# A change to a kernel

A Trainium2 kernel in raw Bass. Each change is traced through the code before it is run; then its result is given, and at the end why.

## The inputs

The reference program's inputs, by name, type and shape:

~~~text
x: float32 [16, 128, 128]
ctx_1024: float32 [16, 77, 128]
mask_Bx1x1xS2_ik0: int32 [16, 1, 1, 77]
L0_xattn_Wq: float32 [128, 128]
L0_xattn_bq: float32 [128]
L0_xattn_Wk: float32 [128, 128]
L0_xattn_bk: float32 [128]
L0_xattn_Wv: float32 [128, 128]
L0_xattn_bv: float32 [128]
L0_xattn_Wo: float32 [128, 128]
L0_xattn_bo: float32 [128]
L0_ffn_centroids: float32 [8, 128]
L0_ffn_ln_g: float32 [8, 128]
L0_ffn_ln_b: float32 [8, 128]
L0_ffn_w1: float32 [8, 512, 128]
L0_ffn_b1: float32 [8, 512]
L0_ffn_w2: float32 [8, 128, 512]
L0_ffn_b2: float32 [8, 128]
L1_xattn_Wq: float32 [128, 128]
L1_xattn_Wk: float32 [128, 128]
L1_xattn_Wv: float32 [128, 128]
L1_xattn_gru_wih: float32 [384, 128]
L1_xattn_gru_whh: float32 [384, 128]
L1_xattn_gru_bih: float32 [384]
L1_xattn_gru_bhh: float32 [384]
L1_xattn_slot_norm_w: float32 [128]
L1_xattn_input_norm_w: float32 [128]
L1_ffn_Wg: float32 [128, 8]
L1_ffn_bg: float32 [8]
L1_ffn_W1: float32 [8, 128, 512]
L1_ffn_b1: float32 [8, 512]
L1_ffn_W2: float32 [8, 512, 128]
L1_ffn_b2: float32 [8, 128]
~~~

## The kernel

This version passes the check below. Parts that the changes do not touch are left out, as marked.

~~~python
from contextlib import ExitStack
import numpy as np
import concourse.bass as bass
from concourse import mybir
F32 = mybir.dt.float32
BF16 = mybir.dt.bfloat16
I32 = mybir.dt.int32
ALU = mybir.AluOpType
ACT = mybir.ActivationFunctionType
X = mybir.AxisListType.X
P = 128
B, S, D = 16, 128, 128
M = 77
H, HD = 16, 8
HV = HD + 1
E, F = 8, 512
FC = F // P
TILES = B * S // P + E - 1
HEAD_GROUPS = ((0, 6), (6, 5), (11, 5))
# ... lines 20 to 32 left out
G = GROUP * S
# ... lines 34 to 36 left out
SLOT_STEPS = ITERS * NG
R_BV, R_BO, R_BG = 0, 128, 256
R_ALL = 264
def need(eng, sem, count):
    if not (isinstance(count, int) and count <= 0):
        eng.wait_ge(sem, count)
def skewed(eng, first, main, last, step):
    lo, hi = main
    for t in range(first, lo):
        step(t, t % 2)
    with eng.Fori(0, (hi - lo) // 2) as i:
        for k in range(2):
            step(i * 2 + (lo + k), (lo + k) % 2)
    for t in range(hi, last + 1):
        step(t, t % 2)
# ... lines 52 to 60 left out
def build(nc, a, out):
    with ExitStack() as ctx:
        def sb(name, shape, dt=F32):
            return ctx.enter_context(nc.sbuf_tensor(name, shape, dt))
        first = ExitStack()
        second = ExitStack()
        def sb1(name, shape, dt=F32):
            return first.enter_context(nc.sbuf_tensor(name, shape, dt))
        def sb2(name, shape, dt=F32):
            return second.enter_context(nc.sbuf_tensor(name, shape, dt))
        def sem(name):
            return ctx.enter_context(nc.semaphore(name))
        bank = [ctx.enter_context(nc.psum_tensor(f"bank{i}", [P, 512], F32)) for i in range(8)]
# ... lines 74 to 78 left out
        gates = sb("gates", [P, 2, E])
        negp = sb("negp", [3, 1])
        ones3 = sb("ones3", [3, P], BF16)
# ... lines 82 to 84 left out
        ctx_ms = sb("ctx_ms", [M, B])
        ctx_ln = sb("ctx_ln", [M, B])
        ctx_r = sb("ctx_r", [M, B])
# ... lines 88 to 94 stand in the diff
        def pair(name, shape, dt=F32):
            return [sb(f"{name}{i}", shape, dt) for i in range(2)]
        xh_all = sb("xh_all", [P, B, D])
        res_all = sb("res_all", [P, B, D])
        aff_all = sb("aff_all", [P, B, E])
# ... lines 100 to 116 left out
        tile_e = sb("tile_e", [P, TILES])
        tile_tab = sb("tile_tab", [P, TILES], I32)
        share = sb("share", [P, B])
# ... lines 120 to 126 stand in the diff
        bias3 = sb("bias3", [3, E * EB], BF16)
        att = pair("att", [M + 1, G])
        ones_f = sb("ones_f", [P, P])
        brz = sb("brz", [P, 2])
        bhn = sb("bhn", [P, 1])
        def pair1(name, shape, dt=F32):
            return [sb1(f"{name}{i}", shape, dt) for i in range(2)]
# ... lines 134 to 146 stand in the diff
        mv = pair1("mv", [P, 2])
        lnv = pair1("lnv", [P, 1])
        rstd = pair1("rstd", [P, 1])
        xn = pair1("xn", [P, D])
        xnT = pair1("xnT", [P, S])
        qT = pair1("qT", [P, S])
        xbo = pair1("xbo", [P, D])
        kblk = pair1("kblk", [P, H, M])
        smax = pair1("smax", [P, H])
        probs = pair1("probs", [P, H, M])
        pT = pair1("pT", [M, 4, S])
        rden = pair1("rden", [P, H])
        o_sb = pair1("o_sb", [P, D])
        oT = pair1("oT", [P, S])
        x1 = pair1("x1", [P, D])
        st1 = pair1("st1", [P, 6])
        mv1 = pair1("mv1", [P, 2])
        lnv1 = pair1("lnv1", [P, 1])
        rstd1 = pair1("rstd1", [P, 1])
        xin = pair1("xin", [P, D])
        st2 = pair1("st2", [P, 6])
        mv2 = pair1("mv2", [P, 2])
        lnv2 = pair1("lnv2", [P, 1])
        rstd2 = pair1("rstd2", [P, 1])
        xinT = pair1("xinT", [P, S])
# ... lines 172 to 174 left out
        tile_rows = sb2("tile_rows", [P, TILES, D])
        xt, xtT, hid, hidT = ([sb2(f"{n}{i}", shape) for i in range(2)] for n, shape in (("xt", [P, D]), ("xtT", [P, P]), ("hid", [P, F]), ("hidT", [P, FC, P])))
# ... lines 177 to 206 left out
        ld_const, ld_rows, ld_x, ld_ctx, ld_w1 = sem("ld_const"), sem("ld_rows"), sem("ld_x"), sem("ld_ctx"), sem("ld_w1")
        ld_ctxT = [sem("ld_ctxT0"), sem("ld_ctxT1")]
        memset_ready = sem("memset_ready")
        mask_ready, neg_ready, kproj, kT_ready, kT_mask = (sem(n) for n in ("mask_ready", "neg_ready", "kproj", "kT_ready", "kT_mask"))
        small_ready, abproj, ab_ready = sem("small_ready"), sem("abproj"), sem("ab_ready")
        ctxsq_ready, ctxms_ready, ctxln_ready, ctxr_ready = (sem(n) for n in ("ctxsq_ready", "ctxms_ready", "ctxln_ready", "ctxr_ready"))
        cproj, v_ready, vw_ready, kq_ready, kqT_done, kqT_ready = (sem(n) for n in ("cproj", "v_ready", "vw_ready", "kq_ready", "kqT_done", "kqT_ready"))
        lnx_st, lnx_mv, lnx_ln, lnx_r, xn_ready = (sem(n) for n in ("lnx_st", "lnx_mv", "lnx_ln", "lnx_r", "xn_ready"))
        xbo_ready, kblk_ready = sem("xbo_ready"), sem("kblk_ready")
        xnT_done, xnT_ready, q_done, q_ready = (sem(n) for n in ("xnT_done", "xnT_ready", "q_done", "q_ready"))
        s_done, max_ready, sub_ready, exp_ready = (sem(n) for n in ("s_done", "max_ready", "sub_ready", "exp_ready"))
        pT_done, pT_ready, pv_done = sem("pT_done"), sem("pT_ready"), sem("pv_done")
        rden_ready, o_ready, oT_done, oT_ready, wo_done = (sem(n) for n in ("rden_ready", "o_ready", "oT_done", "oT_ready", "wo_done"))
        x1_ready, st1_ready, mv1_ready, ln1_ready, r1_ready, xin_ready = (sem(n) for n in ("x1_ready", "st1_ready", "mv1_ready", "ln1_ready", "r1_ready", "xin_ready"))
        st2_ready, mv2_ready, ln2_ready, r2_ready, xh_ready = (sem(n) for n in ("st2_ready", "mv2_ready", "ln2_ready", "r2_ready", "xh_ready"))
        res_ready, xinT_done, xinT_ready, aff_done, aff_ready = (sem(n) for n in ("res_ready", "xinT_done", "xinT_ready", "aff_done", "aff_ready"))
        stored = sem("stored")
        consts2_ready, zeroed = sem("consts2_ready"), sem("zeroed")
# ... lines 225 to 227 left out
                self.scatter0, self.gather0 = 16 * B * l, 16 * GROUP * l
        layers = [Layer(0), Layer(1)]
        (chain, onehot_ready, rank_done, total_done, pos_ready, tab_ready, share_in, share_exp, share_ready,
# ... lines 231 to 237 stand in the diff
        h_ready, sq_ready, ss_done, rs_chain, diag_ready, rb_done, hs_ready = (
            sem(n) for n in ("h_ready", "sq_ready", "ss_done", "rs_chain", "diag_ready", "rb_done", "hs_ready"))
        c_done, cmax_ready, csub_ready, cexp_ready, rsq_ready, crec_ready, att_ready = (
            sem(n) for n in ("c_done", "cmax_ready", "csub_ready", "cexp_ready", "rsq_ready", "crec_ready", "att_ready"))
        asum_done, arec_ready, attn_ready, gh_done, gx_done = (sem(n) for n in ("asum_done", "arec_ready", "attn_ready", "gh_done", "gx_done"))
        hnb_ready, tr_ready, tz_ready, u_ready, un_ready, nn_ready, dd_ready, e_ready = (
            sem(n) for n in ("hnb_ready", "tr_ready", "tz_ready", "u_ready", "un_ready", "nn_ready", "dd_ready", "e_ready"))
        hb_done, x3_chain, gmv3_ready, gln3_ready, gr3_ready, x3_ready, x3T_done, x3T_ready, logit_done, logit_ready = (
            sem(n) for n in ("hb_done", "x3_chain", "gmv3_ready", "gln3_ready", "gr3_ready", "x3_ready", "x3T_done", "x3T_ready", "logit_done", "logit_ready"))
        fin_chain, fin_ready = sem("fin_chain"), sem("fin_ready")
        def route_vector(dve, l):
# ... lines 249 to 256 left out
            if l == 0:
                nc.vector.tensor_scalar(share[:], amax[:], -1.0, None, ALU.mult).then_inc(share_in, 1)
            else:
                nc.vector.tensor_tensor(eg[:], aff_all[:], peak, ALU.subtract).then_inc(share_in, 1)
# ... lines 261 to 290 left out
            nc.vector.reciprocal(share[:], share[:]).then_inc(share_ready, 1)
# ... lines 292 to 318 left out
        def load_experts(sp, l):
            if l:
                sp.wait_ge(down_done, TILES)
            for half in range(2):
                lo, hi = half * E // 2, (half + 1) * E // 2
                sp.dma_start(weights[:, lo:hi, :], a[f"wf{l}"][:, lo:hi, :]).then_inc(weights_loaded, 16)
# ... lines 325 to 327 left out
        def experts_sync(sp, l):
            L = layers[l]
            sp.wait_ge(scattered, L.scatter0 + 16 * B)
            sp.dma_start(tile_rows[:, 0:EARLY, :], span(xs_dram[l], 0, EARLY)).then_inc(tiles_early, 16)
            sp.dma_start(tile_rows[:, EARLY:, :], span(xs_dram[l], EARLY, TILES)).then_inc(tiles_late, 16)
            for lo, hi in STORES:
                sp.wait_ge(y_ready, L.tile0 + hi)
                sp.dma_start(span(ys_dram[l], lo, hi), tile_rows[:, lo:hi, :]).then_inc(y_stored, 16)
        def expert_of(eng, j):
            return eng.value_load(tile_tab[0:1, bass.ds(j, 1)], min_val=0, max_val=E - 1)
        def experts_tensor(pe, l):
            L = layers[l]
            def rows_turn(j, p):
                pe.wait_ge(xt_ready, L.tile0 + (j + 1))
                nc.tensor.transpose(bank[p][:, 0:P], xt[p][:], ident).then_inc(xtT_done, 1)
            def step(j, p):
                fixed = isinstance(j, int)
                if not fixed or j < TILES:
                    e = expert_of(pe, j)
                    pe.wait_ge(xtT_ready, L.tile0 + (j + 1))
# ... lines 348 to 352 left out
                if not fixed or j >= 1:
# ... lines 354 to 357 left out
                    nc.tensor.matmul(y, ones3[:], bias3[:, bass.ds(e * EB + F, D)], start=True, stop=False)
                    for c in range(FC):
                        last = nc.tensor.matmul(y, hidT[1 - p][:, c, :],
                                                weights[:, bass.ds(e, 1), F + c * D:F + (c + 1) * D].rearrange("p o f -> p (o f)"),
                                                start=False, stop=c == FC - 1)
                    last.then_inc(down_done, 1)
                if not fixed or j < TILES:
                    pe.wait_ge(hid_ready, L.tile0 + (j + 1))
                    for c in range(FC):
                        last = nc.tensor.transpose(bank[4 + p][:, c * P:(c + 1) * P], hid[p][:, c * P:(c + 1) * P], ident)
                    last.then_inc(hidT_done, 1)
            pe.wait_ge(weights_loaded, 32 * (l + 1))
            pe.wait_ge(bias_loaded, 48 * (l + 1))
            rows_turn(0, 0)
            skewed(pe, 0, (2, 22), TILES, step)
        def experts_gpsimd(pool, l):
# ... lines 374 to 380 stand in the diff
            skewed(pool, EARLY, (EARLY, 22), TILES - 1, step)
        def experts_scalar(act, l):
            L = layers[l]
            def step(j, p):
                act.wait_ge(up_done, L.tile0 + (j + 1))
                nc.scalar.activation(hid[p][:], bank[2 + p][:], ACT.Silu if l else ACT.Relu).then_inc(hid_ready, 1)
            skewed(act, 0, (2, 22), TILES - 1, step)
        def experts_vector(dve, l):
# ... lines 389 to 399 stand in the diff
                    rows_turned(j + 1, 1 - p)
                if not fixed or j >= 1:
                    dve.wait_ge(down_done, L.tile0 + j)
                    nc.vector.tensor_copy(tile_rows[:, bass.ds(j - 1, 1), :].rearrange("p o d -> p (o d)"), bank[6 + 1 - p][:, 0:D]).then_inc(y_ready, 1)
                if not fixed or j < TILES:
                    dve.wait_ge(hidT_done, L.tile0 + (j + 1))
                    nc.vector.tensor_copy(hidT[p][:].rearrange("p c t -> p (c t)"), bank[4 + p][:]).then_inc(hidT_ready, 1)
# ... lines 407 to 413 stand in the diff
            sp.dma_start(consts[:], a["consts"]).then_inc(ld_const, 16)
            sp.dma_start(vecs[:], a["vecs"]).then_inc(ld_const, 16)
            sp.dma_start(w0[:], a["w0"]).then_inc(ld_const, 16)
            sp.dma_start(ctxT_all[:], a["ctxT_all"]).then_inc(ld_const, 16)
            sp.dma_start(x_all[:, 0:4, :], a["x"][0:4].rearrange("b s d -> s b d")).then_inc(ld_x, 16)
            sp.dma_start(w1[:], a["w1"]).then_inc(ld_w1, 16)
            sp.dma_start(gru[:], a["gru"]).then_inc(ld_w1, 16)
            sp.dma_start(gates[:], a["gates"]).then_inc(ld_w1, 16)
            sp.dma_start(x_all[:, 4:B, :], a["x"][4:B].rearrange("b s d -> s b d")).then_inc(ld_x, 16)
            def load(b, p):
                need(sp, cproj, 2 * (b - 1))
                sp.dma_start(ctxT[p][:], a["ctxT"][b:b + 1] if isinstance(b, int) else a["ctxT"][bass.ds(b, 1)]).then_inc(ld_ctxT[p], 16)
            skewed(sp, 0, (2, B), B - 1, load)
            sp.wait_ge(memset_ready, 9)
            for l in range(2):
                sp.dma_start(xs_dram[l].rearrange("(j p) d -> p j d", p=P), zero[:].unsqueeze(1).broadcast_to([P, TILES, D])).then_inc(zeroed, 16)
# ... lines 430 to 438 left out
        def _(pool):
            nc.gpsimd.memset(v_all[:], 1.0).then_inc(memset_ready, 1)
            nc.gpsimd.memset(ones3[:], 1.0).then_inc(memset_ready, 1)
# ... lines 442 to 444 left out
            nc.gpsimd.memset(ones_f[:], 1.0).then_inc(memset_ready, 1)
            nc.gpsimd.memset(ones_e[:], 1.0).then_inc(memset_ready, 1)
            nc.gpsimd.memset(zero[:], 0.0).then_inc(memset_ready, 1)
# ... lines 448 to 454 stand in the diff
            pool.wait_ge(ld_x, 32)
            def step(b, p):
                need(pool, s_done, 3 * (b - 1))
# ... lines 458 to 463 stand in the diff
                pool.wait_ge(xin_ready, b + 1)
                nc.gpsimd.tensor_tensor(res_all[:, bass.ds(b, 1), :].rearrange("p o d -> p (o d)"), x1[p][:], xin[p][:], ALU.add).then_inc(res_ready, 1)
# ... lines 466 to 474 stand in the diff
            def slot_step(s, g):
                p = g % 2
                pool.wait_ge(nn_ready, s + 1)
                nc.gpsimd.tensor_tensor(dd[p][:], hT[:, g * G:(g + 1) * G], nn[p][:], ALU.subtract).then_inc(dd_ready, 1)
            skewed_groups(pool, 0, (4, 12), SLOT_STEPS - 1, slot_step)
            pool.wait_ge(x3_ready, NG)
            scatter(pool, 1)
            experts_gpsimd(pool, 1)
            gather(pool, 1)
# ... lines 484 to 494 stand in the diff
            nc.scalar.activation(ctx_ln[:], ctx_ms[:], ACT.Ln, scale=1.0 / D, bias=eps_rms[0:M, :]).then_inc(ctxln_ready, 1)
            act.wait_ge(ctxln_ready, 1)
            nc.scalar.activation(ctx_r[:], ctx_ln[:], ACT.Exp, scale=-0.5).then_inc(ctxr_ready, 1)
            act.wait_ge(ctxr_ready, 1)
            def rstd_of(b, mv_ready, mvt, ln_t, ln_sem, r_t, r_sem):
                act.wait_ge(mv_ready, b + 1)
                nc.scalar.activation(ln_t[:], mvt[:, 1:2], ACT.Ln, bias=eps_ln[:]).then_inc(ln_sem, 1)
                act.wait_ge(ln_sem, b + 1)
                nc.scalar.activation(r_t[:], ln_t[:], ACT.Exp, scale=-0.5).then_inc(r_sem, 1)
            def context(b, p):
                act.wait_ge(cproj, 2 * b + 2)
                need(act, kqT_done, b - 1)
                nc.scalar.activation(kq[p][:], bank[2 + p][0:M, 0:D], ACT.Copy, scale=ctx_r[:, bass.ds(b, 1)]).then_inc(kq_ready, 1)
                nc.scalar.activation(vw_all[:, bass.ds(b, 1), :].rearrange("p o d -> p (o d)"), bank[2 + p][0:M, D:], ACT.Copy,
                                     scale=ctx_r[:, bass.ds(b, 1)]).then_inc(vw_ready, 1)
# ... lines 510 to 516 stand in the diff
                    act.wait_ge(xnT_done, t + 2)
                    nc.scalar.copy(xnT[1 - p][:], bank[6][:, 0:P]).then_inc(xnT_ready, 1)
                for q in range(4):
                    if not fixed or 0 <= t - 1 < B:
                        n = (t - 1) * 4 + q
                        act.wait_ge(pT_done, n + 1)
                        need(act, pv_done, n - 1)
                        nc.scalar.copy(pT[q % 2][:], bank[3 + q % 2][0:M, :].rearrange("m (i s) -> m i s", i=4)).then_inc(pT_ready, 1)
                    if q == 1 and (not fixed or 0 <= t + 1 < B):
                        act.wait_ge(q_done, t + 2)
                        need(act, s_done, 3 * t)
                        nc.scalar.activation(qT[1 - p][:], bank[6][:, P:2 * P], ACT.Identity, scale=HD ** -0.5, bias=bq[:]).then_inc(q_ready, 1)
# ... lines 529 to 542 stand in the diff
                act.wait_ge(mv_sem, g + 1)
                nc.scalar.activation(gln[:], gmv[:, :, 1:2].rearrange("p b o -> p (b o)"), ACT.Ln, bias=eps_ln[:]).then_inc(ln_sem, 1)
                act.wait_ge(ln_sem, g + 1)
                nc.scalar.activation(gr[:], gln[:], ACT.Exp, scale=-0.5).then_inc(r_sem, 1)
# ... lines 547 to 550 left out
            def slot_step(s, g):
                fixed = isinstance(s, int)
# ... lines 553 to 571 left out
            for g in range(NG):
                group_rstd(g, gmv3_ready, gln3_ready, gr3_ready)
                act.wait_ge(x3T_done, g + 1)
                nc.scalar.copy(x3T[g % 2][:], bank[4 + g][:]).then_inc(x3T_ready, 1)
# ... lines 576 to 578 left out
        def _(dve):
            dve.wait_ge(ld_ctx, 32)
# ... lines 581 to 584 left out
            nc.vector.tensor_scalar(neg3[:], mask_f[0:3, :], 0.0, negp[:], ALU.is_equal, ALU.mult).then_inc(neg_ready, 1)
            nc.vector.tensor_scalar(bq[:], vecs[:, V_BQ:V_BQ + 1], HD ** -0.5, None, ALU.mult).then_inc(small_ready, 1)
            nc.vector.tensor_copy(upper[:], consts[:, C_UPPER:C_UPPER + P]).then_inc(consts2_ready, 1)
            nc.vector.tensor_tensor(brz[:], vecs[:, V_BIH:V_BIH + 2], vecs[:, V_BHH:V_BHH + 2], ALU.add).then_inc(consts2_ready, 1)
            nc.vector.tensor_scalar(bhn[:], vecs[:, V_BHH + 2:V_BHH + 3], 0.5, None, ALU.mult).then_inc(consts2_ready, 1)
            dve.wait_ge(consts2_ready, 3)
            nc.vector.tensor_scalar(brz[:], brz[:], 0.5, None, ALU.mult).then_inc(consts2_ready, 1)
            nc.vector.tensor_scalar(wslot[:], vecs[:, V_WSLOT:V_WSLOT + 1], D ** -0.5, None, ALU.mult).then_inc(small_ready, 1)
            for c in range(3):
                lo, hi = c * 512, min((c + 1) * 512, B * M)
                dve.wait_ge(kproj, c + 1)
# ... lines 596 to 602 stand in the diff
            def context(b, p):
                dve.wait_ge(cproj, 2 * b + 1)
                if isinstance(b, int) and b == 0:
                    dve.wait_ge(memset_ready, 9)
                nc.vector.tensor_tensor(
                    v_all[:, bass.ds(b, 1), :].rearrange("m o (h c) -> m (o h) c", c=HV)[:, :, 0:HD],
                    bank[p][0:M, 0:D].rearrange("m (h c) -> m h c", c=HD),
                    rows[0:M, R_BV:R_BV + D].rearrange("m (h c) -> m h c", c=HD), ALU.add).then_inc(v_ready, 1)
                dve.wait_ge(kqT_done, b + 1)
                nc.vector.tensor_scalar(kq_all[:, bass.ds(b, 1), :].rearrange("p o m -> p (o m)"), bank[4 + p][:, 0:M], wslot[:], None,
                                        ALU.mult).then_inc(kqT_ready, 1)
            dve.wait_ge(small_ready, 2)
            dve.wait_ge(ld_bias, 32)
            left = bias_in
            for k in range(3):
                nc.vector.tensor_copy(bias_part[:, :, k, :], left[:]).then_inc(bias_split, 1)
                if k < 2:
                    dve.wait_ge(bias_split, k + 1)
                    nc.vector.tensor_tensor(bias_left[:], left[:], bias_part[:, :, k, :], ALU.subtract).then_inc(bias_chain, 1)
                    dve.wait_ge(bias_chain, k + 1)
# ... lines 623 to 684 stand in the diff
            def group_norm(g, src, chain, base_count, mv_sem, r_sem, dst, dst_sem):
                for i in range(GROUP):
                    nc.vector.bn_stats(gst[:, i, :], src[:, i, :]).then_inc(chain, 1)
                dve.wait_ge(chain, base_count + GROUP)
                for i in range(GROUP):
                    last = nc.vector.bn_aggr(gmv[:, i, :], gst[:, i, :])
                last.then_inc(mv_sem, 1)
                dve.wait_ge(mv_sem, g + 1)
                nc.vector.tensor_tensor(dst, src, gmv[:, :, 0:1].broadcast_to([P, GROUP, D]), ALU.subtract).then_inc(chain, 1)
                dve.wait_ge(chain, base_count + GROUP + 1)
                dve.wait_ge(r_sem, g + 1)
                nc.vector.tensor_tensor(dst, dst, gr[:].unsqueeze(2).broadcast_to([P, GROUP, D]), ALU.mult).then_inc(dst_sem, 1)
            for g in range(NG):
# ... lines 698 to 701 left out
                nc.vector.tensor_tensor(f_all[:, gb, :], f_all[:, gb, :], share[:, gb].unsqueeze(2).broadcast_to([P, GROUP, D]), ALU.mult).then_inc(x2_chain, 1)
                dve.wait_ge(x2_chain, K * g + 1)
                dve.wait_ge(res_ready, B)
                nc.vector.tensor_tensor(x2_all[:, gb, :], f_all[:, gb, :], res_all[:, gb, :], ALU.add).then_inc(x2_chain, 1)
# ... lines 706 to 713 left out
            def slot_step(s, g):
                fixed = isinstance(s, int)
                p = g % 2
                now = not fixed or 0 <= s < SLOT_STEPS
                before = not fixed or 0 <= s - 1 < SLOT_STEPS
                after = not fixed or s + 1 < SLOT_STEPS
                g0 = (g - 1) % NG
                h0 = hT[:, g0 * G:(g0 + 1) * G]
                if before:
                    dve.wait_ge(asum_done, s)
                    nc.vector.reciprocal(arec[1 - p][:], bank[3][0:M, :]).then_inc(arec_ready, 1)
                    dve.wait_ge(arec_ready, s)
                    nc.vector.tensor_tensor(attn[1 - p][:], att[1 - p][0:M, :], arec[1 - p][:], ALU.mult).then_inc(attn_ready, 1)
                if now:
                    dve.wait_ge(rb_done, s + 1)
                    nc.vector.tensor_tensor(hs[p][:], hT[:, g * G:(g + 1) * G], bank[1][:], ALU.mult).then_inc(hs_ready, 1)
                    dve.wait_ge(c_done, s + 1)
                    sc = bank[2][0:M, :].rearrange("m (b s) -> m b s", s=S)
                    nc.vector.tensor_reduce(cmax[p][:], sc, X, ALU.max).then_inc(cmax_ready, 1)
                    dve.wait_ge(cmax_ready, s + 1)
                    nc.vector.tensor_tensor(ex[p][:], sc, cmax[p][:].unsqueeze(2).broadcast_to([M, GROUP, S]), ALU.subtract).then_inc(csub_ready, 1)
                if after:
# ... lines 736 to 739 left out
                    nc.vector.tensor_scalar(ms[q][:], bank[0][:, 0:GROUP], 1.0 / D, RMS_EPS, ALU.mult, ALU.add).then_inc(rs_chain, 1)
# ... lines 741 to 794 left out
            for g in range(NG):
# ... lines 796 to 798 left out
                nc.vector.tensor_tensor(f_all[:, gb, :], f_all[:, gb, :], share[:, gb].unsqueeze(2).broadcast_to([P, GROUP, D]), ALU.mult).then_inc(fin_chain, 1)
                dve.wait_ge(fin_chain, g + 1)
                nc.vector.tensor_tensor(f_all[:, gb, :], f_all[:, gb, :], x2_all[:, gb, :], ALU.add).then_inc(fin_ready, 1)
        @block.tensor
        def _(pe):
            pe.wait_ge(ld_const, 64)
            for c in range(3):
                lo, hi = c * 512, min((c + 1) * 512, B * M)
                nc.tensor.matmul(bank[5 + c][:, 0:hi - lo], w0[:, 1, :], ctxT_all[:, lo:hi], start=True, stop=True).then_inc(kproj, 1)
# ... lines 808 to 811 left out
            def project(b, p):
                pe.wait_ge(ld_ctxT[p], (b - p) * 8 + 16)
                need(pe, v_ready, b - 1)
                nc.tensor.matmul(bank[p][0:M, 0:D], ctxT[p][:], w0[:, 2, :], start=True, stop=True).then_inc(cproj, 1)
                need(pe, vw_ready, b - 1)
                nc.tensor.matmul(bank[2 + p][0:M, :], ctxT[p][:], ab[:], start=True, stop=True).then_inc(cproj, 1)
            def turn(b, p):
                pe.wait_ge(kq_ready, b + 1)
                need(pe, kqT_ready, b - 1)
                nc.tensor.transpose(bank[4 + p][:, 0:M], kq[p][:], ident[0:M, 0:M]).then_inc(kqT_done, 1)
# ... lines 822 to 832 left out
            def p_turn(b, par, q):
                n = b * 4 + q
                need(pe, pT_ready, n - 1)
                for i in range(4):
                    last = nc.tensor.transpose(bank[3 + q % 2][0:M, i * S:(i + 1) * S], probs[par][:, 4 * q + i, :], ident)
                last.then_inc(pT_done, 1)
            def p_value(b, q):
                n = b * 4 + q
                pe.wait_ge(pT_ready, n + 1)
                if q == 0:
                    need(pe, o_ready, b)
                for i in range(4):
                    h = 4 * q + i
                    last = nc.tensor.matmul(bank[5][:, h * HV:(h + 1) * HV], pT[q % 2][:, i, :],
                                            v_all[:, bass.ds(b, 1), h * HV:(h + 1) * HV].rearrange("m o c -> m (o c)"), start=True, stop=True)
                last.then_inc(pv_done, 1)
            def step(t, p):
                fixed = isinstance(t, int)
# ... lines 851 to 898 stand in the diff
            pe.wait_ge(pos_ready, 1)
            experts_tensor(pe, 0)
            pe.wait_ge(y_ready, TILES)
            for g in range(NG):
                pe.wait_ge(gx_ready, g + 1)
                for i in range(GROUP):
                    last = nc.tensor.transpose(bank[4 + g][:, i * P:(i + 1) * P], gx[g % 2][:, i, :], ident)
                last.then_inc(gT_done, 1)
            def slot_step(s, g):
                fixed = isinstance(s, int)
                p = g % 2
                now = not fixed or 0 <= s < SLOT_STEPS
                before = not fixed or 0 <= s - 1 < SLOT_STEPS
                after = not fixed or s + 1 < SLOT_STEPS
# ... lines 913 to 920 left out
                if before:
                    h0 = hT[:, g0 * G:(g0 + 1) * G]
# ... lines 923 to 926 left out
                    nc.tensor.matmul(bank[6][:], gru[:, 1, 2 * D:], h0, start=True, stop=True).then_inc(gh_done, 1)
# ... lines 928 to 977 left out
def kernel(**inputs):
# ... lines 979 to 982 left out
    packed = {
# ... lines 984 to 988 left out
        "ctxT_all": i["ctx_1024"].transpose(2, 0, 1).reshape(D, B * M),
        "mask": i["mask_Bx1x1xS2_ik0"].reshape(1, B * M),
        "vecs": np.concatenate([col(i[n]) for n in (
            "L0_xattn_bq", "L0_xattn_bk", "L1_xattn_input_norm_w", "L1_xattn_slot_norm_w", "L1_xattn_gru_bih", "L1_xattn_gru_bhh")], axis=1),
        "rows": np.concatenate([i["L0_xattn_bv"], i["L0_xattn_bo"], i["L1_ffn_bg"]])[None],
        "w0": np.stack([i[f"L0_xattn_W{n}"] for n in "qkvo"], axis=1),
        "w1": np.stack([i[f"L1_xattn_W{n}"] for n in "qkv"], axis=1),
        "gru": np.stack([i["L1_xattn_gru_wih"].T, i["L1_xattn_gru_whh"].T], axis=1),
        "gates": np.stack([i["L0_ffn_centroids"].T, i["L1_ffn_Wg"]], axis=1),
    }
    def experts(up, down):
        return np.concatenate([up.transpose(1, 0, 2), down.reshape(E, FC, P, D).transpose(2, 0, 1, 3).reshape(P, E, FC * D)], axis=2)
    def biases(b1, b2):
        return np.concatenate([b1, b2], axis=1).reshape(BIAS_ROWS, P)
    packed |= {
# ... lines 1004 to 1010 stand in the diff
    for name, v in packed.items():
        v = np.ascontiguousarray(v)
        arrays[f"in_{name}"] = v
# ... lines 1014 to 1018 left out
~~~

## The check

Each version is built for the chip and then run in the instruction-level simulator with its race detector on. The run must end, and the outputs must be finite and agree with the reference within bounds. A version can fail by a data race, a semaphore race, a deadlock, NaN or inf, wrong values, a read of memory that it has not written, or a refusal by the build. The simulator fills memory that was never written with NaN and refuses most reads of bytes that still belong to an earlier tile.

## Change 1, to the kernel above

~~~diff
--- before.py
+++ after.py
@@ -88,7 +88,7 @@
         wslot = sb("wslot", [P, 1])
         bq = sb("bq", [P, 1])
         eps_ln = sb("eps_ln", [P, 1])
-        hold = sb("hold", [1, 1])
+        hold = sb("hold", [1, 3])
         eps_rms = sb("eps_rms", [P, 1])
         ident = consts[:, C_IDENT:C_IDENT + P]
         headmask = consts[:, C_HEAD:C_HEAD + H]
@@ -120,7 +120,7 @@
         eg = sb("eg", [P, B, E])
         zero = sb("zero", [P, D])
         weights = sb("weights", [P, E, W_ALL])
-        ln_gb = sb("ln_gb", [P, 2, E])
+        ln_gb = sb("ln_gb", [P, 2, E, D])
         bias_in = sb("bias_in", [BIAS_ROWS, 2, P])
         bias_left = sb("bias_left", [BIAS_ROWS, 2, P])
         bias_part = sb("bias_part", [BIAS_ROWS, 2, 3, P], BF16)
@@ -134,13 +134,12 @@
         x_all = sb1("x_all", [P, B, D])
         v_all = sb1("v_all", [M, B, H * HV])
         w0 = sb1("w0", [P, 4, D])
-        ctx_all = sb1("ctx_all", [M, B, D])
+        ctx_all, ctx_sq = res_all[0:M], xh_all[0:M]
         ctxT_all = sb1("ctxT_all", [P, B * M])
         mask_i = sb1("mask_i", [P, B * M], I32)
         mask_f = sb1("mask_f", [P, B * M])
         neg3 = sb1("neg3", [3, B * M], BF16)
         kT_all = sb1("kT_all", [P, B * M])
-        ctx_sq = sb1("ctx_sq", [M, B, D])
         ctxT = pair1("ctxT", [P, M])
         kq = pair1("kq", [M, D])
         st = pair1("st", [P, 6])
@@ -231,7 +230,7 @@
          scattered, xtT_done, xtT_ready, up_done, hid_ready, hidT_done, hidT_ready, down_done, y_ready) = (sem(n) for n in (
              "chain", "onehot_ready", "rank_done", "total_done", "pos_ready", "tab_ready", "share_in", "share_exp", "share_ready",
              "scattered", "xtT_done", "xtT_ready", "up_done", "hid_ready", "hidT_done", "hidT_ready", "down_done", "y_ready"))
-        tiles_early, tiles_late, xt_ready, y_stored, weights_loaded = sem("tiles_early"), sem("tiles_late"), sem("xt_ready"), sem("y_stored"), sem("weights_loaded")
+        tiles_early, tiles_late, xg_ready, xt_ready, y_stored, weights_loaded = sem("tiles_early"), sem("tiles_late"), sem("xg_ready"), sem("xt_ready"), sem("y_stored"), sem("weights_loaded")
         ld_bias, bias_split, bias_chain, bias_loaded = (sem(n) for n in ("ld_bias", "bias_split", "bias_chain", "bias_loaded"))
         gathered = [sem(f"gathered{g}") for g in range(NG)]
         x2_chain, gmv_ready, gln_ready, gr_ready, gx_ready, gT_done = (sem(n) for n in ("x2_chain", "gmv_ready", "gln_ready", "gr_ready", "gx_ready", "gT_done"))
@@ -374,7 +373,16 @@
             L = layers[l]
             def step(j, p):
                 need(pool, xtT_done, L.tile0 + (j - 1))
-                nc.gpsimd.tensor_copy(xt[p][:], tile_rows[:, bass.ds(j, 1), :].rearrange("p o d -> p (o d)")).then_inc(xt_ready, 1)
+                src = tile_rows[:, bass.ds(j, 1), :].rearrange("p o d -> p (o d)")
+                if l == 0:
+                    e = expert_of(pool, j)
+                    nc.gpsimd.tensor_tensor(xt[p][:], src, ln_gb[:, 0, bass.ds(e, 1), :].rearrange("p o d -> p (o d)"), ALU.mult).then_inc(xg_ready, 1)
+                    pool.wait_ge(xg_ready, j + 1)
+                    nc.gpsimd.tensor_tensor(xt[p][:], xt[p][:], ln_gb[:, 1, bass.ds(e, 1), :].rearrange("p o d -> p (o d)"), ALU.add).then_inc(xt_ready, 1)
+                else:
+                    nc.gpsimd.tensor_copy(xt[p][:], src).then_inc(xt_ready, 1)
+            if l == 0:
+                pool.wait_ge(ld_bias, 32)
             pool.wait_ge(tiles_early, 16 * (l + 1))
             skewed(pool, 0, (2, EARLY), EARLY - 1, step)
             pool.wait_ge(tiles_late, 16 * (l + 1))
@@ -389,11 +397,7 @@
             L = layers[l]
             def rows_turned(j, p):
                 dve.wait_ge(xtT_done, L.tile0 + (j + 1))
-                if l == 0:
-                    e = expert_of(dve, j)
-                    nc.vector.tensor_scalar(xtT[p][:], bank[p][:, 0:P], ln_gb[:, 0, bass.ds(e, 1)], ln_gb[:, 1, bass.ds(e, 1)], ALU.mult, ALU.add).then_inc(xtT_ready, 1)
-                else:
-                    nc.vector.tensor_copy(xtT[p][:], bank[p][:, 0:P]).then_inc(xtT_ready, 1)
+                nc.vector.tensor_copy(xtT[p][:], bank[p][:, 0:P]).then_inc(xtT_ready, 1)
             def step(j, p):
                 fixed = isinstance(j, int)
                 if not fixed or j + 1 < TILES:
@@ -407,7 +411,7 @@
             rows_turned(0, 0)
             skewed(dve, 0, (2, 22), TILES, step)
         SLOT_MAIN = (2, 10)
-        MAIN = (4, 14)
+        MAIN = (4, 12)
         block = ctx.enter_context(nc.Block())
         @block.sync
         def _(sp):
@@ -448,7 +452,7 @@
             nc.gpsimd.memset(att[0][:], ATT_EPS)
             nc.gpsimd.memset(att[1][:], ATT_EPS).then_inc(memset_ready, 1)
             pool.wait_ge(ld_ctx, 32)
-            nc.gpsimd.tensor_tensor(ctx_sq[:], ctx_all[:], ctx_all[:], ALU.mult).then_inc(ctxsq_ready, 1)
+            nc.gpsimd.tensor_tensor(ctx_sq, ctx_all, ctx_all, ALU.mult).then_inc(ctxsq_ready, 1)
             pool.wait_ge(kT_ready, 3)
             pool.wait_ge(ld_const, 64)
             pool.wait_ge(ld_rows, 32)
@@ -458,6 +462,7 @@
                 nc.gpsimd.tensor_tensor(
                     kblk[p][:], kT_all[:, bass.ds(b * M, M)].unsqueeze(1).broadcast_to([P, H, M]),
                     headmask.unsqueeze(2).broadcast_to([P, H, M]), ALU.mult).then_inc(kblk_ready, 1)
+            def with_bias(b, p):
                 need(pool, x1_ready, b - 1)
                 nc.gpsimd.tensor_tensor(xbo[p][:], x_all[:, bass.ds(b, 1), :].rearrange("p o d -> p (o d)"), rows[:, R_BO:R_BO + D], ALU.add).then_inc(xbo_ready, 1)
             def residual(b, p):
@@ -466,9 +471,11 @@
             def both(t, p):
                 if not isinstance(t, int) or t + 1 < B:
                     step(t + 1, 1 - p)
-                if not isinstance(t, int) or 0 <= t - 2:
-                    residual(t - 2, p)
-            skewed(pool, -1, MAIN, B + 1, both)
+                if not isinstance(t, int) or 0 <= t - 3 < B:
+                    residual(t - 3, 1 - p)
+                if not isinstance(t, int) or 0 <= t - 1 < B:
+                    with_bias(t - 1, 1 - p)
+            skewed(pool, -1, MAIN, B + 2, both)
             scatter(pool, 0)
             experts_gpsimd(pool, 0)
             gather(pool, 0)
@@ -484,11 +491,11 @@
         @block.scalar
         def _(act):
             act.dma_start(mask_i[:], a["mask"].partition_broadcast(P)).then_inc(ld_ctx, 16)
-            act.dma_start(ctx_all[:], a["ctx"].rearrange("b m d -> m b d")).then_inc(ld_ctx, 16)
+            act.dma_start(ctx_all, a["ctx"].rearrange("b m d -> m b d")).then_inc(ld_ctx, 16)
             act.dma_start(rows[:], a["rows"].partition_broadcast(P)).then_inc(ld_rows, 16)
             act.dma_start(negp[:], a["negp"]).then_inc(ld_rows, 16)
             act.dma_start(bias_in[:], a["biases"]).then_inc(ld_bias, 16)
-            act.dma_start(ln_gb[:], a["ln_gb"]).then_inc(ld_bias, 16)
+            act.dma_start(ln_gb[:], a["ln_gb"].partition_broadcast(P)).then_inc(ld_bias, 16)
             act.preload_act_table_set("natural_log_exp_and_others")
             act.wait_ge(memset_ready, 9)
             act.wait_ge(ctxms_ready, 1)
@@ -510,7 +517,12 @@
             skewed(act, 0, (2, B), B - 1, context)
             def step(t, p):
                 fixed = isinstance(t, int)
-                if not fixed or t - 2 >= 0:
+                if not fixed or 0 <= t - 4:
+                    act.wait_ge(xinT_done, t - 3)
+                    nc.scalar.copy(xinT[p][:], bank[7][:, 2 * P:3 * P]).then_inc(xinT_ready, 1)
+                    act.wait_ge(aff_done, t - 3)
+                    nc.scalar.copy(aff_all[:, bass.ds(t - 4, 1), :].rearrange("p o e -> p (o e)"), bank[7][:, 3 * P:3 * P + E]).then_inc(aff_ready, 1)
+                if not fixed or 0 <= t - 2 < B:
                     act.wait_ge(oT_done, t - 1)
                     nc.scalar.copy(oT[p][:], bank[7][:, 0:P]).then_inc(oT_ready, 1)
                 if not fixed or 0 <= t + 1 < B:
@@ -529,14 +541,13 @@
                 if not fixed or 0 <= t < B:
                     act.wait_ge(sub_ready, 3 * t + 3)
                     nc.scalar.activation(probs[p][:], probs[p][:], ACT.Exp).then_inc(exp_ready, 1)
-                if not fixed or t + 2 < B:
-                    rstd_of(t + 2, lnx_mv, mv[p], lnv[p], lnx_ln, rstd[p], lnx_r)
-                if not fixed or t - 2 >= 0:
+                if not fixed or 0 <= t - 2 < B:
                     rstd_of(t - 2, mv1_ready, mv1[p], lnv1[p], ln1_ready, rstd1[p], r1_ready)
-                    rstd_of(t - 2, mv2_ready, mv2[p], lnv2[p], ln2_ready, rstd2[p], r2_ready)
-                    act.wait_ge(xinT_done, t - 1)
-                    nc.scalar.copy(xinT[p][:], bank[7][:, 2 * P:3 * P]).then_inc(xinT_ready, 1)
-            skewed(act, -2, MAIN, B + 1, step)
+                if not fixed or 0 <= t - 3 < B:
+                    rstd_of(t - 3, mv2_ready, mv2[1 - p], lnv2[1 - p], ln2_ready, rstd2[1 - p], r2_ready)
+                if not fixed or t + 3 < B:
+                    rstd_of(t + 3, lnx_mv, mv[1 - p], lnv[1 - p], lnx_ln, rstd[1 - p], lnx_r)
+            skewed(act, -3, MAIN, B + 3, step)
             route_scalar(act, 0)
             experts_scalar(act, 0)
             def group_rstd(g, mv_sem, ln_sem, r_sem):
@@ -596,7 +607,7 @@
                 nc.vector.scalar_tensor_tensor(kT_all[:, lo:hi], bank[5 + c][:, 0:hi - lo], vecs[:, V_BK:V_BK + 1], mask_f[:, lo:hi],
                                                ALU.add, ALU.mult).then_inc(kT_ready, 1)
             dve.wait_ge(ctxsq_ready, 1)
-            nc.vector.tensor_reduce(ctx_ms[:], ctx_sq[:], X, ALU.add).then_inc(ctxms_ready, 1)
+            nc.vector.tensor_reduce(ctx_ms[:], ctx_sq, X, ALU.add).then_inc(ctxms_ready, 1)
             dve.wait_ge(abproj, 2)
             nc.vector.tensor_scalar(ab[:, 0:D], bank[0][:, 0:D], vecs[:, V_WIN:V_WIN + 1], None, ALU.mult).then_inc(ab_ready, 1)
             nc.vector.tensor_scalar(ab[:, D:], bank[1][:, 0:GATES], vecs[:, V_WIN:V_WIN + 1], None, ALU.mult).then_inc(ab_ready, 1)
@@ -623,62 +634,78 @@
                     left = bias_left
             dve.wait_ge(ld_x, 32)
             skewed(dve, 0, (2, B), B - 1, context)
-            def stats(b, src, st_t, st_sem, mv_t, mv_sem):
-                nc.vector.bn_stats(st_t[:], src).then_inc(st_sem, 1)
-                dve.wait_ge(st_sem, b + 1)
-                nc.vector.memset(hold[:], 0.0)
-                nc.vector.bn_aggr(mv_t[:], st_t[:]).then_inc(mv_sem, 1)
+            def normalise(dst, src, mv_t, r_t, ready):
+                nc.vector.tensor_scalar(dst, src, mv_t[:, 0:1], r_t[:], ALU.subtract, ALU.mult).then_inc(ready, 1)
+            def row(t, b):
+                return t[:, bass.ds(b, 1), :].rearrange("p o d -> p (o d)")
             def step(t, p):
                 fixed = isinstance(t, int)
+                if not fixed or t + 3 < B:
+                    nc.vector.bn_stats(st[1 - p][:], row(x_all, t + 3)).then_inc(lnx_st, 1)
+                if not fixed or 0 <= t - 2 < B:
+                    b = t - 2
+                    acc = bank[5][:, 0:H * HV].rearrange("p (h c) -> p h c", c=HV)
+                    dve.wait_ge(pv_done, 4 * b + 4)
+                    nc.vector.reciprocal(rden[p][:], acc[:, :, HD:HV].rearrange("p h c -> p (h c)")).then_inc(rden_ready, 1)
+                if not fixed or t + 3 < B:
+                    dve.wait_ge(lnx_st, t + 4)
+                    nc.vector.memset(hold[:, 0:1], 0.0)
+                    nc.vector.bn_aggr(mv[1 - p][:], st[1 - p][:]).then_inc(lnx_mv, 1)
+                if not fixed or 0 <= t - 2 < B:
+                    dve.wait_ge(rden_ready, b + 1)
+                    need(dve, oT_done, b - 1)
+                    nc.vector.tensor_tensor(o_sb[p][:].rearrange("p (h c) -> p h c", c=HD), acc[:, :, 0:HD],
+                                            rden[p][:].unsqueeze(2).broadcast_to([P, H, HD]), ALU.mult).then_inc(o_ready, 1)
+                if not fixed or 0 <= t - 4:
+                    dve.wait_ge(r2_ready, t - 3)
+                    normalise(row(xh_all, t - 4), xin[p][:], mv2[p], rstd2[p], xh_ready)
+                if not fixed or 0 <= t + 2 < B:
+                    dve.wait_ge(lnx_r, t + 3)
+                    need(dve, xnT_done, t + 1)
+                    normalise(xn[p][:], row(x_all, t + 2), mv[p], rstd[p], xn_ready)
                 if not fixed or 0 <= t < B:
-                    for g, (h0, n) in enumerate(HEAD_GROUPS):
-                        src = bank[g][:, 0:n * M].rearrange("p (h m) -> p h m", m=M)
+                    def scores(g):
+                        h0, n = HEAD_GROUPS[g]
+                        return bank[g][:, 0:n * M].rearrange("p (h m) -> p h m", m=M), smax[p][:, h0:h0 + n], probs[p][:, h0:h0 + n, :], n
+                    def largest(g):
+                        src, top, _, n = scores(g)
                         dve.wait_ge(s_done, 3 * t + g + 1)
-                        nc.vector.tensor_reduce(smax[p][:, h0:h0 + n], src, X, ALU.max).then_inc(max_ready, 1)
+                        nc.vector.tensor_reduce(top, src, X, ALU.max).then_inc(max_ready, 1)
+                    def less(g):
+                        src, top, dst, n = scores(g)
                         dve.wait_ge(max_ready, 3 * t + g + 1)
                         need(dve, pT_done, 4 * (t - 1))
-                        nc.vector.tensor_tensor(probs[p][:, h0:h0 + n, :], src, smax[p][:, h0:h0 + n].unsqueeze(2).broadcast_to([P, n, M]),
-                                                ALU.subtract).then_inc(sub_ready, 1)
-                if not fixed or t + 2 < B:
-                    b = t + 2
-                    stats(b, x_all[:, bass.ds(b, 1), :].rearrange("p o d -> p (o d)"), st[p], lnx_st, mv[p], lnx_mv)
-                if not fixed or t - 2 >= 0:
+                        nc.vector.tensor_tensor(dst, src, top.unsqueeze(2).broadcast_to([P, n, M]), ALU.subtract).then_inc(sub_ready, 1)
+                    largest(0)
+                    less(0)
+                    largest(1)
+                    less(1)
+                    largest(2)
+                    less(2)
+                if not fixed or 0 <= t - 2 < B:
                     b = t - 2
                     dve.wait_ge(wo_done, b + 1)
                     dve.wait_ge(xbo_ready, b + 1)
                     need(dve, res_ready, b - 1)
                     nc.vector.tensor_tensor(x1[p][:], bank[7][:, P:2 * P], xbo[p][:], ALU.add).then_inc(x1_ready, 1)
-                    dve.wait_ge(x1_ready, b + 1)
-                    stats(b, x1[p][:], st1[p], st1_ready, mv1[p], mv1_ready)
-                if not fixed or t + 2 < B:
-                    b = t + 2
-                    dve.wait_ge(lnx_r, b + 1)
-                    need(dve, xnT_done, b - 1)
-                    nc.vector.tensor_scalar(xn[p][:], x_all[:, bass.ds(b, 1), :].rearrange("p o d -> p (o d)"), mv[p][:, 0:1], rstd[p][:],
-                                            ALU.subtract, ALU.mult).then_inc(xn_ready, 1)
-                if not fixed or t - 2 >= 0:
-                    b = t - 2
-                    dve.wait_ge(r1_ready, b + 1)
-                    nc.vector.tensor_scalar(xin[p][:], x1[p][:], mv1[p][:, 0:1], rstd1[p][:], ALU.subtract, ALU.mult).then_inc(xin_ready, 1)
-                    dve.wait_ge(xin_ready, b + 1)
-                    stats(b, xin[p][:], st2[p], st2_ready, mv2[p], mv2_ready)
-                    dve.wait_ge(r2_ready, b + 1)
-                    nc.vector.tensor_scalar(xh_all[:, bass.ds(b, 1), :].rearrange("p o d -> p (o d)"), xin[p][:], mv2[p][:, 0:1], rstd2[p][:],
-                                            ALU.subtract, ALU.mult).then_inc(xh_ready, 1)
-                if not fixed or 0 <= t - 1 < B:
-                    b = t - 1
-                    acc = bank[5][:, 0:H * HV].rearrange("p (h c) -> p h c", c=HV)
-                    dve.wait_ge(pv_done, 4 * b + 4)
-                    nc.vector.reciprocal(rden[1 - p][:], acc[:, :, HD:HV].rearrange("p h c -> p (h c)")).then_inc(rden_ready, 1)
-                    dve.wait_ge(rden_ready, b + 1)
-                    need(dve, oT_done, b - 1)
-                    nc.vector.tensor_tensor(o_sb[1 - p][:].rearrange("p (h c) -> p h c", c=HD), acc[:, :, 0:HD],
-                                            rden[1 - p][:].unsqueeze(2).broadcast_to([P, H, HD]), ALU.mult).then_inc(o_ready, 1)
-                if not fixed or t - 2 >= 0:
-                    b = t - 2
-                    dve.wait_ge(aff_done, b + 1)
-                    nc.vector.tensor_copy(aff_all[:, bass.ds(b, 1), :].rearrange("p o e -> p (o e)"), bank[7][:, 3 * P:3 * P + E]).then_inc(aff_ready, 1)
-            skewed(dve, -2, MAIN, B + 1, step)
+                if not fixed or 0 <= t - 3 < B:
+                    dve.wait_ge(r1_ready, t - 2)
+                    normalise(xin[1 - p][:], x1[1 - p][:], mv1[1 - p], rstd1[1 - p], xin_ready)
+                if not fixed or 0 <= t - 2 < B:
+                    dve.wait_ge(x1_ready, t - 1)
+                    nc.vector.bn_stats(st1[p][:], x1[p][:]).then_inc(st1_ready, 1)
+                if not fixed or 0 <= t - 3 < B:
+                    dve.wait_ge(xin_ready, t - 2)
+                    nc.vector.bn_stats(st2[1 - p][:], xin[1 - p][:]).then_inc(st2_ready, 1)
+                if not fixed or 0 <= t - 2 < B:
+                    dve.wait_ge(st1_ready, t - 1)
+                    nc.vector.memset(hold[:, 1:2], 0.0)
+                    nc.vector.bn_aggr(mv1[p][:], st1[p][:]).then_inc(mv1_ready, 1)
+                if not fixed or 0 <= t - 3 < B:
+                    dve.wait_ge(st2_ready, t - 2)
+                    nc.vector.memset(hold[:, 2:3], 0.0)
+                    nc.vector.bn_aggr(mv2[1 - p][:], st2[1 - p][:]).then_inc(mv2_ready, 1)
+            skewed(dve, -3, MAIN, B + 3, step)
             dve.wait_ge(aff_ready, B)
             route_vector(dve, 0)
             experts_vector(dve, 0)
@@ -851,48 +878,56 @@
                 now = not fixed or 0 <= t < B
                 before = not fixed or 0 <= t - 1 < B
                 after = not fixed or 0 <= t + 1 < B
-                old = not fixed or t - 2 >= 0
+                old = not fixed or 0 <= t - 2 < B
+                oldest = not fixed or 0 <= t - 4
+                def scores(g):
+                    h0, n = HEAD_GROUPS[g]
+                    need(pe, sub_ready, 3 * (t - 1) + g + 1)
+                    dst = bank[g][:, 0:n * M]
+                    nc.tensor.matmul(dst, qT[p][:], kblk[p][:, h0:h0 + n, :].rearrange("p h m -> p (h m)"), start=True, stop=False)
+                    nc.tensor.matmul(dst.rearrange("p (h m) -> p h m", m=M), ones3[:], neg3[:, bass.ds(t * M, M)].unsqueeze(1).broadcast_to([3, n, M]),
+                                     start=False, stop=True).then_inc(s_done, 1)
                 if now:
                     pe.wait_ge(q_ready, t + 1)
                     pe.wait_ge(kblk_ready, t + 1)
-                    for g, (h0, n) in enumerate(HEAD_GROUPS):
-                        need(pe, sub_ready, 3 * (t - 1) + g + 1)
-                        dst = bank[g][:, 0:n * M]
-                        nc.tensor.matmul(dst, qT[p][:], kblk[p][:, h0:h0 + n, :].rearrange("p h m -> p (h m)"), start=True, stop=False)
-                        nc.tensor.matmul(dst.rearrange("p (h m) -> p h m", m=M), ones3[:], neg3[:, bass.ds(t * M, M)].unsqueeze(1).broadcast_to([3, n, M]),
-                                         start=False, stop=True).then_inc(s_done, 1)
-                if old:
-                    pe.wait_ge(o_ready, t - 1)
-                    need(pe, aff_ready, t - 2)
-                    nc.tensor.transpose(bank[7][:, 0:P], o_sb[p][:], ident).then_inc(oT_done, 1)
+                    scores(0)
+                if oldest:
+                    pe.wait_ge(xin_ready, t - 3)
+                    pe.wait_ge(x1_ready, min(t - 2, B) if fixed else t - 2)
+                    nc.tensor.transpose(bank[7][:, 2 * P:3 * P], xin[p][:], ident).then_inc(xinT_done, 1)
+                if now:
+                    scores(1)
+                if oldest:
+                    pe.wait_ge(xinT_ready, t - 3)
+                    nc.tensor.matmul(bank[7][:, 3 * P:3 * P + E], xinT[p][:], gates[:, 0, :], start=True, stop=True).then_inc(aff_done, 1)
+                if now:
+                    scores(2)
                 if after:
                     pe.wait_ge(xn_ready, t + 2)
                     need(pe, q_ready, t + 1)
                     nc.tensor.transpose(bank[6][:, 0:P], xn[1 - p][:], ident).then_inc(xnT_done, 1)
+                if old:
+                    pe.wait_ge(o_ready, t - 1)
+                    need(pe, aff_ready, t - 3)
+                    nc.tensor.transpose(bank[7][:, 0:P], o_sb[p][:], ident).then_inc(oT_done, 1)
                 if before:
                     pe.wait_ge(exp_ready, t)
                     p_turn(t - 1, 1 - p, 0)
                     p_turn(t - 1, 1 - p, 1)
+                if after:
+                    pe.wait_ge(xnT_ready, t + 2)
+                    nc.tensor.matmul(bank[6][:, P:2 * P], w0[:, 0, :], xnT[1 - p][:], start=True, stop=True).then_inc(q_done, 1)
                 if old:
                     pe.wait_ge(oT_ready, t - 1)
                     nc.tensor.matmul(bank[7][:, P:2 * P], oT[p][:], w0[:, 3, :], start=True, stop=True).then_inc(wo_done, 1)
                 if before:
                     p_value(t - 1, 0)
-                if after:
-                    pe.wait_ge(xnT_ready, t + 2)
-                    nc.tensor.matmul(bank[6][:, P:2 * P], w0[:, 0, :], xnT[1 - p][:], start=True, stop=True).then_inc(q_done, 1)
-                if before:
                     p_turn(t - 1, 1 - p, 2)
                     p_value(t - 1, 1)
                     p_turn(t - 1, 1 - p, 3)
                     p_value(t - 1, 2)
                     p_value(t - 1, 3)
-                if old:
-                    pe.wait_ge(xin_ready, t - 1)
-                    nc.tensor.transpose(bank[7][:, 2 * P:3 * P], xin[p][:], ident).then_inc(xinT_done, 1)
-                    pe.wait_ge(xinT_ready, t - 1)
-                    nc.tensor.matmul(bank[7][:, 3 * P:3 * P + E], xinT[p][:], gates[:, 0, :], start=True, stop=True).then_inc(aff_done, 1)
-            skewed(pe, -1, MAIN, B + 1, step)
+            skewed(pe, -1, MAIN, B + 3, step)
             pe.wait_ge(memset_ready, 9)
             pe.wait_ge(consts2_ready, 4)
             route_tensor(pe, 0)
@@ -1004,7 +1039,7 @@
         "wf0": experts(i["L0_ffn_w1"].transpose(0, 2, 1), i["L0_ffn_w2"].transpose(0, 2, 1)),
         "wf1": experts(i["L1_ffn_W1"], i["L1_ffn_W2"]),
         "biases": np.stack([biases(i["L0_ffn_b1"], i["L0_ffn_b2"]), biases(i["L1_ffn_b1"], i["L1_ffn_b2"])], axis=1),
-        "ln_gb": np.stack([i["L0_ffn_ln_g"].T, i["L0_ffn_ln_b"].T], axis=1),
+        "ln_gb": np.stack([i["L0_ffn_ln_g"], i["L0_ffn_ln_b"]]).reshape(1, 2 * E * D),
     }
     nc = bacc.Bacc("TRN2", target_bir_lowering=False, num_devices=1)
     arrays, handles = {}, {}
~~~

### Trace

1. The hunks in order.
- `hold` grows to [1, 3], one column per memset.
- `ln_gb` grows to [P, 2, E, D] fp32.
- `ctx_all` and `ctx_sq` become views of `res_all[0:M]` and `xh_all[0:M]`.
- New semaphore `xg_ready`.
- `experts_gpsimd` applies gain and bias for l == 0 into `xt[p]` and calls `expert_of(pool, j)`; `rows_turned` becomes a plain copy.
- `MAIN` becomes (4, 12).
- Pool `both`: `residual(t - 3)`, new `with_bias(t - 1)`, last step B + 2.
- The `ln_gb` DMA gets `partition_broadcast`; host packing becomes (1, 2·E·D).
- ACT, DVE and PE `step` are reskewed to last step B + 3; the `aff_all` copy out of `bank[7]` moves from DVE to ACT.

2. Space. `ln_gb` goes from 64 to 8192 bytes per partition (+8128). Dropping two [M, B, D] tensors frees 16384 bytes in `first`. The `second` phase keeps the +8128; several of its tensors are left out, so no total can be formed.

3. Guards. The loop covers t = 4..11. Indices t+3 ≤ 14 and t−4 ≥ 0 stay within 0..15. The last step t = 19 handles batch 15 for t−4, and pool's t = 18 handles `residual(15)`.

4. Aliases. Does `xh_all` row 0 overwrite `ctx_sq` early? DVE reads it in the `tensor_reduce` that increments `ctxms_ready`; ACT waits `ctxms_ready ≥ 1` before any `rstd_of`, and `normalise(row(xh_all, 0))` waits `r2_ready ≥ 1`. `res_all` row 0 is written by pool after `xin_ready ≥ 1`, which descends from DVE's `dve.wait_ge(ctxsq_ready, 1)`. Both close.

5. Expert gain. `xt[p]` holds tokens × D and `ln_gb[:, 0, e, :]` is the D-vector on every partition; `stack(...).reshape(1, 2*E*D)` has order (2, E, D), matching. All operands are SBUF, legal on GpSimd. `xg_ready ≥ j + 1` orders the multiply before the add, `ld_bias ≥ 32` covers the load, and `xtT_done ≥ j − 1` guards the `xt[p]` rewrite. Is `tile_tab` written before pool's `value_load`? Its writer and `scatter` are left out; not decided here.

6. `bank[7]` in step t. PE writes xinT(t−4) after `x1_ready ≥ t−2`, which is DVE's last read (x1 of t−3, itself after wo and the oT copy of t−3). The aff matmul waits `xinT_ready ≥ t−3`. oT(t−2) waits `aff_ready ≥ t−3`, ACT's copy of aff(t−4). wo waits `oT_ready ≥ t−1`. The next xinT waits `x1_ready ≥ t−1`. At t = 18 and 19 the x1 wait caps at 16. Does xinT(15) at t = 19 follow ACT's aff(14) copy of step 18? oT is skipped at t = 18, so `aff_ready ≥ 15` is never waited on by PE. xinT(15) waits `xin_ready ≥ 16`, from DVE step 18, which waits `r1_ready ≥ 16` from ACT step 17 only. DVE step 18 also waits `r2_ready ≥ 15`, again ACT step 17. PE's aff(14) waits `xinT_ready ≥ 15`, which precedes the aff copy. So PE's transpose into `bank[7][:, 256:384]` at t = 19 is unordered with ACT's read of `bank[7][:, 384:392]` at t = 18. The Trainium skill, "PSUM — Partial Sum Buffer", states that two engines on one bank × quadrant collide even at disjoint columns. This is a bank conflict on every schedule's ordering graph: `xin_ready` reaches 16 independently, and PE has nothing else in step 19, so it issues right behind aff(14), just as ACT starts the copy.

7. The head of the same chain. At t = 2, 3 `need(pe, aff_ready, t−3)` is skipped and no aff exists. oT(1) at t = 3 must follow DVE's x1(0) read of step 2; `oldest` is off at t = 3, so `x1_ready` is not waited on. oT(1) waits `o_ready ≥ 2`, from DVE step 3, which comes after x1(0) in DVE order, with `dve.wait_ge(x1_ready, 1)` in step 2 between them. Closed. oT(0) at t = 2 meets only setup use of `bank[7]`, reached through `kblk_ready` after `kT_ready ≥ 3`.

8. `xin[p]` rewrite. DVE step t writes xin(t−3) into the slot of t−5 after `r1_ready ≥ t−2`. PE read it in xinT(t−5) at step t−1. ACT step t−1 waits `xinT_done ≥ t−4` before producing r1(t−3): closed. Pool's `residual(t−5)` read is covered by `res_ready ≥ t−4`, waited on in DVE step t−1. `x1[p]` for batch b waits `res_ready ≥ b−1`.

9. Statistics. `mv[1-p]` for t+3 overwrites t+1, last read by DVE's normalise at step t−1 and ACT's Ln(t+1). DVE waited `lnx_r ≥ t+2` at step t−1; the normalise read precedes the write on DVE, with scores work waiting on later counts between. ACT's `rstd` write for t+3 waits `lnx_mv ≥ t+4`, issued after that normalise. `mv1`, `rstd1`: aggr(t−2) at step t follows normalise(t−4) of step t−1, which `xin_ready ≥ t−3` confirmed. `rstd2` for t−3 waits `mv2_ready ≥ t−2`, from the end of DVE step t, while normalise(t−5) ran at step t−1. ACT observed `xnT_done ≥ t+2` and `sub_ready` from later DVE work; DVE's queue is strict FIFO per the same page.

10. Deadlock at a middle trip, t = 6. DVE needs `pv_done ≥ 20` (PE step 5), `r2_ready ≥ 3` and `lnx_r ≥ 9` (ACT step 5), `s_done` 19..21 (PE step 6). PE step 6 needs `q_ready ≥ 7` (ACT 5), `xin_ready ≥ 3`, `x1_ready ≥ 4` (DVE 5), then `xinT_ready ≥ 3` from the top of ACT 6, `o_ready ≥ 5` from early DVE 6. DVE then needs `wo_done ≥ 5`, `xbo_ready ≥ 5` (pool 5), `res_ready ≥ 3` (pool 5, needing `xin_ready ≥ 3`). ACT 6 ends on `mv1_ready ≥ 5`, `mv2_ready ≥ 4`, `lnx_mv ≥ 10`, all DVE 6. Pool 6 needs `s_done ≥ 18`, `xin_ready ≥ 4`, `x1_ready ≥ 4`. Every wait points back; no cycle.

11. `hold` columns repeat once per step, with waits on later DVE instructions between repeats. `bank[5]`: `p_value(b, 0)` waits `o_ready ≥ b`, satisfied by early DVE step b+1; `bank[6]` keeps `q_ready` and `xnT_ready`.

12. Weighing. The build has one open item, space in the second phase, which cannot be summed. The steady state closes and no deadlock appears. The finding is step 6: at t = 19 PE's `transpose(bank[7][:, 2*P:3*P], ...)` has no wait on `aff_ready ≥ 15`, and ACT's copy of aff(14) reads the same bank. The bytes are disjoint, so the report depends on the detector treating conflicts by bank; the check lists bank conflicts as races. The forecast is a data race on `bank[7]` in the tail.

Verdict before the run: it fails with a data race (chance of passing: 22 in 100).

### Result

The version failed with a data race.

~~~text
PsumBankConflict: PSUM bank conflict (core 0): Activation READ(bank7) and the earlier PE WRITE(bank7) both use PSUM bank 7, partitions 0-31, and nothing orders them: the earlier instruction is PE instruction #756 and engine Activation is only synchronized with PE instructions through #755.
Prior Instruction I-4131 :  PE Matmult wait:S[x1_ready]>=16 out=[dt.float32@bank7_set+256:[[512, 128], [1, 128]]] in=[dt.float32@consts_set:[[712, 128], [1, 128]], dt.float32@xin1_set:[[128, 128], [1, 128]]] start_tensor_calc=True stop_tensor_calc=True is_transpose=True tile_size=(128, 128) tile_position=(0, 0)  update:S[xinT_done]++1
Current Instruction I-1332 : ACT TensorCopy wait:S[aff_done]>=15 out=[dt.float32@aff_all_set+112:[[128, 128], [1, 8]]] in=[dt.float32@bank7_set+384:[[512, 128], [1, 8]]]  update:S[aff_ready]++1
~~~

## Trying a fix

Step 6 found this. PE's `I-4131`, waiting `x1_ready` ≥ 16, transposes xin(15); Activation's `I-1332`, waiting `aff_done` ≥ 15, reads aff(14) from `bank[7]`. The `oldest` branch needs `aff_ready` ≥ t − 4 before its transpose, because no `oT` wait runs at t = 18.

~~~diff
--- before.py
+++ after.py
@@ -895,4 +895,5 @@
                     pe.wait_ge(xin_ready, t - 3)
                     pe.wait_ge(x1_ready, min(t - 2, B) if fixed else t - 2)
+                    need(pe, aff_ready, t - 4)
                     nc.tensor.transpose(bank[7][:, 2 * P:3 * P], xin[p][:], ident).then_inc(xinT_done, 1)
                 if now:
~~~

At t = 19 the new wait asks for 15, the count Activation posts when it has copied aff(14), so the transpose follows that read. Activation needs only PE's step 18 matmul for it, so no cycle forms. In earlier steps the `oT` wait of the step before already gave this count. Space stays unchanged. The remaining risk is a fault hidden behind this one, chiefly Pool's new read of `tile_tab`, whose writer is left out. Chance of passing: 78 in 100.

The patched version passed the check.

The run confirms the wait and the patch cures the fault; the patched version was not run on a chip. All it gives up is the overlap of the xin(15) transpose with that copy. Moving `need(pe, aff_ready, t - 3)` out of `if old:`, at the same place in the step, would also serve. The forecast's `tile_tab` risk did not show.

## Why change 1 failed

The rule: two engines must not touch one PSUM bank × quadrant unordered, even at disjoint columns. The Trainium skill, "PSUM — Partial Sum Buffer", states it, and the detector enforces it.

In the passing kernel each `xinT` transpose stood in a step behind `need(pe, aff_ready, t - 2)`, under the same `old` guard. The change moved it under `oldest`, which runs two steps longer.

On a chip (not run), an overlap would raise `PSUM_COLLISION` and could corrupt `aff_all` row 14, per that page.

The trace in hindsight. One remark is false: step 12 says the check lists bank conflicts as races, but the printed check does not name them; only the result shows one counted so. Step 6 decided the case, naming the reported pair and the missing wait. Its "PE has nothing else in step 19" is loose: the aff(15) matmul follows the transpose there, which changes nothing in the finding. The message settles step 12's doubt: the detector judges by bank, reporting columns from 256 against columns from 384. The run settles step 2's open space sum, since the version built. Step 5 left `tile_tab` undecided on left-out lines; the patched version keeps pool's `expert_of(pool, j)` and passes in the simulator. The trace named no second fault, and none showed.

To carry over. When a software pipeline is reskewed so that stages sharing a PSUM bank run under different guards, run the tail steps by hand and check that any two accesses to one bank × quadrant from different engines are still ordered, as PE's write here had to be behind Activation's last read. A wait inside a stage that has already switched off no longer protects the stages that run on.
